# A change to a kernel

A Trainium2 kernel in raw Bass. Each change is traced through the code before it is run; then its result is given, and at the end why.

## The inputs

From the reference program:

~~~python
kernel_name = 'mk_macaron_d1_jaxref_r4_bab598'
_drawn_inputs = setup_inputs
def setup_inputs(seed: int=0):
    np.random.seed(seed)
    _w = jnp.asarray
    def _L0_attn_setup():
        import jax, jax.numpy as jnp
        import numpy as np
        import math
        HIDDEN = 512
        NUM_HEADS = 16
        HEAD_SIZE = HIDDEN // NUM_HEADS
        BATCH = 2
        SEQ = 512
        key = jax.random.key(seed)
        k_x, k_wq, k_bq, k_wo, k_bo = jax.random.split(key, 5)
        scale_in = 1.0 / math.sqrt(HIDDEN)
        return {'x': jax.random.normal(k_x, (BATCH, SEQ, HIDDEN), dtype=jnp.float32), 'Wqkv': jax.random.normal(k_wq, (HIDDEN, 3 * HIDDEN), dtype=jnp.float32) * scale_in, 'bqkv': jax.random.normal(k_bq, (3 * HIDDEN,), dtype=jnp.float32) * 0.01, 'Wo': jax.random.normal(k_wo, (HIDDEN, HIDDEN), dtype=jnp.float32) * scale_in, 'bo': jax.random.normal(k_bo, (HIDDEN,), dtype=jnp.float32) * 0.01}
    _L0_attn_in = _L0_attn_setup()
    def _L0_ffn_setup():
        import jax, jax.numpy as jnp
        import numpy as np
        B, S, D_IN, D_OUT = (4, 512, 512, 512)
        EPS = 1e-10
        key = jax.random.key(seed)
        kx, kw, kb = jax.random.split(key, 3)
        x = jax.random.normal(kx, (B, S, D_IN), dtype=jnp.float32)
        weight = jax.random.normal(kw, (D_OUT, D_IN), dtype=jnp.float32) * 0.02
        bias = jax.random.normal(kb, (D_OUT,), dtype=jnp.float32) * 0.02
        return {'x': x, 'weight': weight, 'bias': bias}
    _L0_ffn_in = _L0_ffn_setup()
    _d = {'L0_attn_x': _L0_attn_in['x'], 'L0_attn_Wqkv': _L0_attn_in['Wqkv'], 'L0_attn_bqkv': _L0_attn_in['bqkv'], 'L0_attn_Wo': _L0_attn_in['Wo'], 'L0_attn_bo': _L0_attn_in['bo'], 'L0_ffn_weight': _L0_ffn_in['weight'], 'L0_ffn_bias': _L0_ffn_in['bias']}
    _x0 = _d['L0_attn_x']
    _d['L0_attn_x'] = jax.random.normal(jax.random.fold_in(jax.random.key(seed), 1), (4, 1024, 512), dtype=_x0.dtype)
    del _x0
    return _d
def setup_inputs(seed=0):
    import zlib
    import numpy as np
    out = dict(_drawn_inputs(seed))
    spreads = {}
    factors = {'L0_attn_bqkv': 5.845, 'L0_attn_bo': 5.996}
    for name, (base, spread) in spreads.items():
        noise = np.random.default_rng([zlib.crc32(name.encode()), seed]).standard_normal(out[name].shape)
        drawn = base * np.exp(spread * noise) if base else spread * noise
        out[name] = jnp.asarray(drawn.astype(out[name].dtype))
    for name, factor in factors.items():
        out[name] = (out[name] * factor).astype(out[name].dtype)
    return out
~~~

## The kernel

This version passes the check below. Parts that the changes do not touch are left out, as marked.

~~~python
from contextlib import ExitStack
import concourse.bass as bass
from concourse import mybir
F32 = mybir.dt.float32
F32R = mybir.dt.float32r
BF16 = mybir.dt.bfloat16
ALU = mybir.AluOpType
ACT = mybir.ActivationFunctionType
AX = mybir.AxisListType.X
P = 128
B, S, D = 4, 1024, 512
HEADS, HD = 16, 32
TILES = S // P
KC = D // P
GROUPS = HEADS // 4
CW = 512
CHUNKS = S // CW
QPC = CW // P
SCALE = float(HD) ** -0.5
# ... lines 20 to 25 stand in the diff
STEPS = QPC + 2 * QPC
NSTEP = STEPS * GROUPS
NCH = CHUNKS * GROUPS
NO = 11
NX = 7
VG = GROUPS - 1
def step_of(i):
    c, kb = (0, i) if i < QPC else (1, i - QPC)
    return c, kb, max(0, P * kb - CW * c)
def diagonal(i):
    c, kb, _ = step_of(i)
    return kb >= QPC * c
def maxima(b, g, c):
    return [("A", b, g, QPC * c + r, kc) for r in range(QPC) for kc in range(c + 1)]
# ... lines 40 to 80 stand in the diff
    "T2.4 T1.7 F1.6 | A",
# ... lines 82 to 94 stand in the diff
    "V.6 | A",
    "V.7 | A",
# ... lines 97 to 138 stand in the diff
    " | | | W",
    " | | | W",
    "T1.0 | | | W",
    "T1.1 F1.0 B | | | W",
    "T1.2 F1.1 | | | W",
# ... lines 144 to 150 left out
    "T2.7 V.0 | A",
    "P | A",
    "P | A",
    "V.1 | A",
    "M V.2 | A | | W",
# ... lines 156 to 164 stand in the diff
DIRECT = 6
RAW = 4
KEPT = 3
class Slot:
    def __init__(self, b, step, row, rows):
        self.b, self.step, self.row = b, step, row
        self.whole, self.blocks, self.loads, weights = rows
        self.weights = [n for _, n in weights]
    def uses(self):
        return self.blocks + self.whole
def plan():
# ... lines 176 to 182 stand in the diff
        out = []
        for word in text.split():
            if word in nxt:
                u = next(nxt[word], None)
                if u is not None:
# ... lines 188 to 190 left out
            of = ended if kind in ("O", "T3", "F2", "X3") else b + 1
# ... lines 192 to 194 left out
            if kind in ("LV", "LO"):
                of = b
# ... lines 197 to 205 left out
    for b in range(B):
        first = FIRST_ROWS if b == 0 else GROUP0_ROWS
        last = LAST_ROWS if b == B - 1 else GROUP3_ROWS
        for n, text in enumerate(first + GROUP1_ROWS + GROUP2_ROWS + last):
            ended = b if last is LAST_ROWS and n >= STEPS * VG else b - 1
            own = b - 1 if first is FIRST_ROWS and n < STEPS else b
            slots.append(Slot(b, n, None, rows(text, own, ended)))
    slots += [Slot(B, None, q, rows(text, B, B - 1)) for q, text in enumerate(TAIL_ROWS)]
    return slots
# ... lines 215 to 232 stand in the diff
class Banks:
    def __init__(self):
        self.of, self.held, self.full, self.freed = {}, {}, {}, {}
        holder, at, full, freed = [None] * RING, 0, 0, 0
        def take(u, n):
            nonlocal at
            self.of[u], self.held[u] = [], []
            for i in range(n):
                self.of[u].append(at % RING)
                self.held[u].append(holder[at % RING])
                holder[at % RING] = (u, i)
                at += 1
        def use(u):
            nonlocal full, freed
# ... lines 247 to 253 stand in the diff
            use(("setup", k))
        for s in SLOTS:
            if s.step is not None:
                take(("S", s.b, s.step), 4)
# ... lines 258 to 265 stand in the diff
            return ctx.enter_context(nc.sbuf_tensor(name, shape, dt))
        def sem(name):
            return ctx.enter_context(nc.semaphore(name))
        xt = sb("xt", [P, NX, D])
        wfT = sb("wfT", [P, KC, D], F32R)
# ... lines 271 to 274 left out
        hn = sb("hn", [P, 2, D])
        v = sb("v", [P, TILES, D])
        vx = sb("vx", [P, TILES, P])
        kT = [sb(f"kT{n}", [P, 2, S], F32R) for n in range(2)]
        qT = [sb(f"qT{n}", [P, 2, S], F32R) for n in range(2)]
# ... lines 280 to 291 stand in the diff
        small = sb("small", [P, 8])
        st6 = sb("st6", [P, 3, 2, 6])
        mv = sb("mv", [P, 3, TILES, 2])
        ve = sb("ve", [P, 3, TILES])
# ... lines 296 to 313 stand in the diff
        w_kept = [sem(f"w_kept{n}") for n in range(len(WEIGHTS))]
        wqk_in, wv_in, wo_in = [sem(f"wqk_in{j}") for j in range(2)], sem("wv_in"), sem("wo_in")
        st_done = [sem(f"st_done{n}") for n in range(3)]
        mv_done = [sem(f"mv_done{n}") for n in range(3)]
        ve_done = [sem(f"ve_done{n}") for n in range(3)]
        rs_done = [sem(f"rs_done{n}") for n in range(3)]
        hn_done = [sem(f"hn_done{n}") for n in range(3)]
        xb_done = [sem(f"xb_done{n}") for n in range(3)]
        mcol_done = sem("mcol_done")
        x_in = [sem(f"x_in{t}") for t in range(NX)]
        x_out = [sem(f"x_out{t}") for t in range(NX)]
        mrow_in = [sem(f"mrow_in{c}") for c in range(CHUNKS)]
        set_wf, set_wo, set_b = sem("set_wf"), sem("set_wo"), sem("set_b")
        set_pool, set_dve, set_hb = sem("set_pool"), sem("set_dve"), sem("set_hb")
        set_act = sem("set_act")
        def full(u):
            return BANKS.full[u]
        def freed(u, i=0):
            return BANKS.freed[u] + i + 1
        def psum(u, i=0):
# ... lines 334 to 339 stand in the diff
            return b * GROUPS + g + 1
        def step(b, n):
            return b * NSTEP + n
        def blocks(u):
            return psum(u).rearrange("p (k n) -> p k n", k=KC)
# ... lines 345 to 350 left out
        def loaded(w):
            return x_in[XAT[w] % NX], 16 * (XAT[w] // NX + 1)
        def stored(w):
            return x_out[XAT[w] % NX], 16 * (XAT[w] // NX + 1)
        def taker(u):
# ... lines 356 to 361 stand in the diff
            _, b, t = u
            c, r = t // QPC, t % QPC
            at = [(b * NCH + CHUNKS * g + c) % NO for g in range(GROUPS)]
            runs, g = [], 0
            while g < GROUPS:
# ... lines 367 to 401 left out
        def _(sp):
            def load_x(w):
                kind, b, t = w
                if XAT[w] >= NX:
                    sp.wait_ge(x_out[XAT[w] % NX], 16 * (XAT[w] // NX))
                if kind == "X3":
                    sp.wait_ge(*stored(("X1", b, t)))
                sp.dma_start(x_tile(w), (x if kind == "X1" else xscr)[b, P * t:P * t + P, :])\
                    .then_inc(x_in[XAT[w] % NX], 16)
            def load_raw(n):
                w = WEIGHTS[n]
                if n >= RAW:
                    sp.wait_ge(w_split, n - RAW + 1)
                to = raw(n).rearrange("p (k n) -> p k n", k=KC) if w[0] == "QK" else raw(n)
                sp.dma_start(to, source(w)).then_inc(w_raw[n % RAW], 16)
            sp.dma_start(prob[:, 0, :, :], wf.rearrange("(k p) n -> p k n", p=P)).then_inc(set_wf, 16)
            load_x(("X1", 0, 0))
            sp.dma_start(hb[:, :], bf.partition_broadcast(P)).then_inc(set_b, 16)
            sp.dma_start(bo2[:, :], bo.partition_broadcast(P)).then_inc(set_b, 16)
            sp.dma_start(bqk[:, :], bqkv.rearrange("(k p) -> p k", p=P), allow_slow_non_contiguous=True).then_inc(set_b, 16)
# ... lines 422 to 424 left out
            sp.dma_start(v[:, 0:KC, :], wo.rearrange("(k p) n -> p k n", p=P)).then_inc(set_wo, 16)
# ... lines 426 to 429 left out
            def keep(n):
                sp.wait_ge(w_split, n + 1)
                sp.dma_start(wscr[n], home(WEIGHTS[n]).bitcast(F32)).then_inc(w_kept[n], 16)
            def load_qk(u):
                _, b, g, j, _ = u
# ... lines 435 to 437 left out
                sp.wait_ge(w_kept[n], 16)
                sp.wait_ge(ring_full, full(u))
                sp.dma_start(wqk[:, j, :, :, :].rearrange("p l k n -> p l (k n)").bitcast(F32), wscr[n])\
                    .then_inc(wqk_in[j], 16)
            def rows(u):
                _, b, g, c = u
                sp.wait_ge(ring_free, freed(u))
# ... lines 445 to 450 stand in the diff
                    load_x(w)
                elif kind == "LO":
                    sp.wait_ge(ring_full, full(("V", b, TILES - 1)))
                    for g in range(KC):
                        sp.wait_ge(w_kept[WAT["WO", g]], 16)
                        sp.dma_start(wvo[:, :, g, :].bitcast(F32), wscr[WAT["WO", g]]).then_inc(wo_in, 16)
                elif kind == "LV":
                    sp.wait_ge(ring_full, full(("O", b - 1, TILES - 1)))
                    for k in range(KC):
                        sp.wait_ge(w_kept[WAT["WV", k]], 16)
                        sp.dma_start(wvo[:, :, k, :].bitcast(F32), wscr[WAT["WV", k]]).then_inc(wv_in, 16)
            def store(u):
                kind, b, t = u
                w = xw(kind, b, t)
                if kind == "T2":
                    sp.wait_ge(xb_done[1], tile(b, t))
                    sp.dma_start(xscr[b, P * t:P * t + P, :], x_tile(w)).then_inc(x_out[XAT[w] % NX], 16)
                else:
                    sp.wait_ge(ring_free, freed(u))
                    sp.dma_start(out[b, P * t:P * t + P, :], x_tile(w)).then_inc(x_out[XAT[w] % NX], 16)
            for k, s in enumerate(SLOTS):
# ... lines 472 to 477 left out
                for n in SLOTS[k - 1].weights if k else []:
                    keep(n)
                    if n + RAW < len(WEIGHTS):
                        load_raw(n + RAW)
                for w in s.loads:
                    load(w)
# ... lines 484 to 489 stand in the diff
                if u[0] == "F2":
                    store(u)
            for n in range(NX):
                sp.wait_ge(x_out[n], 16 * len(XLOADS[n::NX]))
        @block.gpsimd
        def _(pool):
            nc.gpsimd.memset(ident[:, :], 0.0).then_inc(set_pool, 1)
            nc.gpsimd.memset(mask[:, :], 0.0).then_inc(set_pool, 1)
            nc.gpsimd.memset(ones[:, :], 1.0).then_inc(set_pool, 1)
            nc.gpsimd.memset(small[:, 4:5], -0.5).then_inc(set_pool, 1)
# ... lines 500 to 510 stand in the diff
            def weights(n):
                to = home(WEIGHTS[n])
                pool.wait_ge(w_hi, n + 1)
                nc.gpsimd.tensor_tensor(to[:, LO, :], raw(n), to[:, HI, :].bitcast(F32), ALU.subtract).then_inc(w_split, 1)
# ... lines 515 to 521 left out
            def add_bias(u):
                kind, b, t = u
                l = int(kind[1]) - 1
                to = x_tile(xw(kind, b, t))
                pool.wait_ge(hn_done[l], tile(b, t))
                if (l, b, t) == (1, 0, 0):
                    pool.wait_ge(ring_free, freed(("B", 0)))
                nc.gpsimd.tensor_tensor(to, to, (bo2 if l == 1 else hb)[:, :], ALU.add).then_inc(xb_done[l], 1)
            def split_output(u):
                _, b, t = u
                to = split_tile(u)
# ... lines 533 to 535 left out
                i.then_inc(o_split, 1)
            for k, s in enumerate(SLOTS):
# ... lines 538 to 544 left out
                if s.step is not None:
                    i = s.step % STEPS
                    if diagonal(i):
                        n = step(b, s.step)
                        off = step_of(i)[2]
                        part = prob[:, n % 2, :, off:off + P]
                        pool.wait_ge(s_exp, 4 * n + 4)
                        nc.gpsimd.affine_select(out=part, in_=part, compare_op=ALU.is_ge, fill=0.0, base=0,
                                                pattern=[[0, 4], [1, P]], channel_multiplier=-1).then_inc(masked, 1)
# ... lines 554 to 564 left out
        def _(dve):
# ... lines 566 to 583 left out
            def feedforward_weights():
                for k in range(KC):
                    dve.wait_ge(ring_full, 2 + k)
                    nc.vector.tensor_copy(wfT[:, k, :], psum(setup[1 + k])).then_inc(ring_free, 1)
                dve.wait_ge(set_b, 48)
                dve.wait_ge(set_pool, 6)
                for k in range(KC):
                    nc.vector.tensor_scalar(o[:, 0, P * k:P * k + P], ones[:, :], bqk[:, 2 * KC + k:2 * KC + k + 1], None,
                                            ALU.mult).then_inc(set_dve, 1)
            def stats(w, l):
                _, b, t = w
# ... lines 595 to 598 left out
            def normal(u):
# ... lines 600 to 602 left out
                if k >= 2:
                    dve.wait_ge(ring_full, full(TRANSPOSED[k - 2]))
                dve.wait_ge(rs_done[l], tile(b, t))
                nc.vector.tensor_scalar(hn[:, k % 2, :], x_tile(xw(kind, b, t)), mv[:, l, t, 0:1], rstd[:, l, t:t + 1],
                                        ALU.subtract, ALU.mult).then_inc(hn_done[l], 1)
            def low(u, dst, src, hi, first=None):
                dve.wait_ge(hi_done, split(u))
                if first is None:
                    i = nc.vector.tensor_tensor(dst, src, hi.bitcast(F32), ALU.subtract)
                else:
                    i = nc.vector.scalar_tensor_tensor(dst, src, first[0], hi.bitcast(F32), first[1], ALU.subtract)
                i.then_inc(ring_free, 1)
            def residual(u, l):
                kind, b, t = u
                dve.wait_ge(ring_full, full(u))
                to = x_tile(xw(kind, b, t))
                if l == 1:
                    dve.wait_ge(*loaded(xw(kind, b, t)))
                    nc.vector.tensor_tensor(to, psum(u), to, ALU.add).then_inc(ring_free, 1)
                else:
                    dve.wait_ge(xb_done[l], tile(b, t))
                    nc.vector.scalar_tensor_tensor(to, psum(u), small[:, 5:6], to, ALU.mult, ALU.add).then_inc(ring_free, 1)
# ... lines 625 to 654 stand in the diff
                    dve.wait_ge(ring_full, full(u))
                    nc.vector.tensor_tensor(bo2[:, :], psum(u), bo2[:, :], ALU.add).then_inc(ring_free, 1)
                elif kind == "A":
                    maximum(u)
                elif kind == "P":
                    _, b, g, j, c = u
                    to = (kT, qT)[j][g % 2][:, :, CW * c:CW * c + CW]
# ... lines 662 to 668 stand in the diff
                elif kind in ("T1", "T3"):
                    to = split_tile(taker(u))
# ... lines 671 to 690 stand in the diff
                        w = xw(*u)
                        dve.wait_ge(*loaded(w))
# ... lines 693 to 700 stand in the diff
                    use(u)
                for u in s.uses():
# ... lines 703 to 710 stand in the diff
            nc.scalar.activation(small[:, 6:7], ones[:, 0:1], ACT.Exp).then_inc(set_act, 1)
            nc.scalar.activation(small[:, 7:8], ones[:, 0:1], ACT.Identity).then_inc(set_act, 1)
            act.wait_ge(set_b, 48)
            def high(u):
                kind, b = u[0], u[1]
                act.wait_ge(ring_full, full(u))
                if kind == "P":
                    _, b, g, j, c = u
# ... lines 719 to 725 stand in the diff
                    at = HAT[taker(u)]
                    if at >= 2:
                        act.wait_ge(ring_full, full(HEAVY[at - 2]))
                    i = nc.scalar.activation(split_tile(taker(u))[:, HI, :, :], blocks(u), ACT.Identity)
                i.then_inc(hi_done, 1)
            def keep_values(u):
                _, b, t = u
                act.wait_ge(ring_full, full(u))
                if b and t == 0:
                    act.wait_ge(value_done, step(b - 1, STEPS * VG))
                parts = v_parts(b)
# ... lines 737 to 758 stand in the diff
                    act.wait_ge(w_kept[n - KEPT], 16)
                elif n == DIRECT + 1:
                    act.wait_ge(ring_full, full(("B", 0)))
                nc.scalar.activation(home(WEIGHTS[n])[:, HI, :], raw(n), ACT.Identity).then_inc(w_hi, 1)
            def high_output(u):
                _, b, t = u
# ... lines 765 to 771 stand in the diff
            def exponentials(b, n):
                off = step_of(n % STEPS)[2]
                at = step(b, n)
                for h in range(4):
                    nc.scalar.activation(prob[:, at % 2, h, off:CW], psum(("S", b, n), h)[:, off:CW], ACT.Exp, scale=SCALE)\
# ... lines 777 to 801 stand in the diff
                        high_output(u)
                for u in s.uses():
                    if u[0] == "P":
                        high(u)
# ... lines 806 to 810 left out
        def _(pe):
            def bank_free(u, i=0):
                if BANKS.held[u][i] is None:
                    return
                w, n = BANKS.held[u][i]
                if w[0] == "S":
# ... lines 817 to 822 stand in the diff
            pe.wait_ge(set_pool, 6)
            pe.wait_ge(set_dve, 1)
            nc.tensor.matmul(psum(setup[0])[:, 0:1], ones[:, :], small[:, 0:1], start=True, stop=True).then_inc(ring_full, 1)
            pe.wait_ge(set_dve, 6)
            for k in range(KC):
# ... lines 828 to 830 left out
                t.then_inc(ring_full, 1)
            pe.wait_ge(set_pool, 7)
            def products(u, left, right):
# ... lines 834 to 836 left out
                m.then_inc(ring_full, 1)
            def use(u):
# ... lines 839 to 841 left out
                if kind == "B":
# ... lines 843 to 846 left out
                    m.then_inc(ring_full, 1)
                elif kind in ("T1", "T2", "T3"):
# ... lines 849 to 852 left out
                    m.then_inc(ring_full, 1)
                elif kind in ("F1", "F2"):
                    turned = ("T" + ("1" if kind == "F1" else "3"), b, u[2])
                    pe.wait_ge(ring_free, freed(turned))
# ... lines 857 to 861 left out
                    m.then_inc(ring_full, 1)
                elif kind == "O":
                    t = u[2]
                    pe.wait_ge(wo_in, 16 * KC * min(b + 1, B - 1))
                    pe.wait_ge(o_split, OUTPUTS.index(u) + 1)
                    products(u, lambda x, k: split_tile(u)[:, x, k, :], lambda y, k: wvo[:, y, k, :])
                elif kind == "V":
                    t = u[2]
                    pe.wait_ge(ring_free, freed(("T2", b, t)))
# ... lines 871 to 875 left out
                elif kind == "P":
                    _, b, g, j, c = u
                    if g == 0:
                        pe.wait_ge(ring_free, freed(("T2", b, QPC * c + QPC - 1)))
                    if b or g:
                        pe.wait_ge(wqk_in[j], 16 * (group(b, g) - 1))
# ... lines 882 to 884 left out
                elif kind == "A":
                    _, b, g, qb, kc = u
                    c, r = qb // QPC, qb % QPC
                    n = CW if kc < c else max(2 * P, P * (r + 1))
                    pe.wait_ge(ring_free, freed(("P", b, g, Q_, c)))
                    for term, (x, y) in enumerate(((HI, HI), (LO, HI), (HI, LO))):
                        for h in range(4):
                            if term == 0:
                                bank_free(u, h)
                            row = slice(HD * h, HD * h + HD)
                            m = nc.tensor.matmul(psum(u, h)[:, 0:n], qT[g % 2][row, x, P * qb:P * qb + P],
                                                 kT[g % 2][row, y, CW * kc:CW * kc + n], start=(term == 0), stop=(term == 2))
                    m.then_inc(ring_full, 1)
# ... lines 898 to 908 stand in the diff
                off = min(off, 2 * P)
                u = ("S", b, n)
                for term, (x, y) in enumerate(((HI, HI), (LO, HI), (HI, LO))):
                    for h in range(4):
                        if term == 0:
                            bank_free(u, h)
                        row = slice(HD * h, HD * h + HD)
                        nc.tensor.matmul(psum(u, h)[:, off:CW], kT[g % 2][row, x, P * kb:P * kb + P],
                                         qT[g % 2][row, y, CW * c + off:CW * c + CW], start=(term == 0), stop=False)
                if kb == 0:
                    pe.wait_ge(mrow_in[c], 32 * group(b, g))
                for h in range(4):
                    row = slice(HD * h, HD * h + 2)
                    m = nc.tensor.matmul(psum(u, h)[:, off:CW], onesr[row, :], mneg[row, c, off:CW], start=False, stop=True)
                m.then_inc(s_full, 1)
            def values(b, n):
                g, i = n // STEPS, n % STEPS
                c, kb, off = step_of(i)
                at = step(b, n)
                if kb == 0 and at:
                    pe.wait_ge(accv_free, b * NCH + CHUNKS * g + c)
                if g == 0:
                    pe.wait_ge(v_done, VALUES["V", b, kb] + 1)
                if diagonal(i):
                    pe.wait_ge(masked, 2 * QPC * (b * GROUPS + g) + i % QPC + (QPC if c else 0) + 1)
                else:
                    pe.wait_ge(s_exp, 4 * at + 4)
                for h in range(4):
# ... lines 937 to 963 stand in the diff
_OUTS = [((4, 1024, 512), "float32")]
def kernel(**inputs):
    import numpy as _np
    import concourse.bacc as _bacc
# ... lines 968 to 982 left out
~~~

## The check

Each version is built for the chip and then run in the instruction-level simulator with its race detector on. The run must end, and the outputs must be finite and agree with the reference within bounds. A version can fail by a data race, a semaphore race, a deadlock, NaN or inf, wrong values, a read of memory that it has not written, or a refusal by the build. The simulator fills memory that was never written with NaN and refuses most reads of bytes that still belong to an earlier tile.

## Change 1, to the kernel above

~~~diff
--- before.py
+++ after.py
@@ -20,6 +20,7 @@
 EPS_LN = 1e-5
 EPS_FFN = 1e-10
 NEG = -1e30
+BIG = 3e38
 HI, LO = 0, 1
 K_, Q_ = 0, 1
 W_COLUMN = {K_: D, Q_: 0}
@@ -40,41 +41,41 @@
 def pieces(b, g):
     return [("P", b, g, K_, 0), ("P", b, g, Q_, 0), ("P", b, g, K_, 1), ("P", b, g, Q_, 1)]
 GROUP0_ROWS = (
-    "P | A | LO",
-    "P | A",
-    "M P | A",
-    "P | A | X3.0",
-    " | A | X3.1",
-    "O.0 | A | X3.2",
+    "C P | A | LO",
+    "N P | A",
+    "M P | A | X3.0",
+    "P | A | X3.1",
+    "C O.0 | A | X3.2",
     "O.1 | A",
-    "M T3.0 O.2 | A | X3.3",
-    "F2.0 | A",
+    "N T3.0 O.2 | A | X3.3",
+    "M F2.0 | A",
     "T3.1 O.3 | A | X3.4",
     "F2.1 | A",
-    "O.4 | A",
+    "T3.2 O.4 | A",
+    "F2.2 | A",
 )
 GROUP1_ROWS = (
+    "C P | A",
+    "N P | A",
+    "M P | A | X3.5",
     "P | A",
-    "T3.2 P | A",
-    "M P | A",
-    "P | A | X3.5",
-    "F2.2 | A",
-    "T3.3 O.5 | A | X3.6",
+    "C T3.3 O.5 | A | X3.6",
     "F2.3 | A",
-    "M T3.4 O.6 | A | X3.7",
-    "F2.4 | A",
+    "N T3.4 O.6 | A | X3.7",
+    "M F2.4 | A",
     "T3.5 O.7 | A",
-    "T3.6 F2.5 | A | LV",
-    "T3.7 F2.6 | A",
+    "T3.6 F2.5 | A",
+    "T3.7 F2.6 | A | LV",
+    "F2.7 | A",
 )
 GROUP2_ROWS = (
-    "P | A | X1.0",
-    "P | A | X1.1",
+    "C P | A | X1.0",
+    "N P | A | X1.1",
     "M P | A | X1.2",
-    "F2.7 T1.0 P | A | X1.3",
-    "T1.1 F1.0 | A | X1.4",
+    "T1.0 P | A | X1.3",
+    "C T1.1 F1.0 | A | X1.4",
     "T1.2 F1.1 | A | X1.5",
-    "T2.0 T1.3 F1.2 | A | X1.6",
+    "N T2.0 T1.3 F1.2 | A | X1.6",
     "M T2.1 T1.4 F1.3 | A | X1.7",
     "T2.2 T1.5 F1.4 | A",
     "T2.3 T1.6 F1.5 | A",
@@ -82,13 +83,13 @@
     "T2.5 F1.7 | A",
 )
 GROUP3_ROWS = (
-    "T2.6 P | A",
-    "T2.7 P | A",
+    "C T2.6 P | A",
+    "N T2.7 P | A",
     "M V.0 | A",
     "P | A",
-    "P | A",
+    "C P | A",
     "V.1 | A",
-    "V.2 | A",
+    "N V.2 | A",
     "M V.3 | A",
     "V.4 | A",
     "V.5 | A",
@@ -97,42 +98,42 @@
 )
 FIRST_ROWS = (
     "P | A",
-    "P | A | | W",
+    "N P | A | | W",
     "M P | A",
     "P | A | | W",
-    " | A",
+    "C | A",
     "V.4 | A | | W",
-    "V.5 | A",
-    "V.6 M | A | | W",
+    "N V.5 | A",
+    "M V.6 | A | | W",
     "V.7 | A",
     " | A | | W",
     " | A",
     " | A | | W",
 )
 LAST_ROWS = (
-    " | A",
-    " | A",
+    "C | A",
+    "N | A",
     "M | | X3.0",
     " | | X3.1",
-    " | | X3.2",
-    " | | X3.3",
-    "O.0",
-    "O.1",
+    "C | | X3.2",
+    "O.0 | | X3.3",
+    "N O.1",
     "T3.0 O.2 | | X3.4",
-    "F2.0 | | X3.5",
-    "T3.1 O.3",
+    "T3.1 F2.0",
+    "O.3 | | X3.5",
     "T3.2 F2.1",
+    "T3.3 F2.2",
 )
 TAIL_ROWS = (
-    "T3.3 F2.2 | | X3.6",
-    "F2.3 | | X3.7",
+    "C F2.3 | | X3.6",
+    " | | X3.7",
     "O.4",
     "O.5",
     "T3.4 O.6",
-    "F2.4",
     "T3.5 O.7",
-    "T3.6 F2.5",
-    "T3.7 F2.6",
+    "T3.6 F2.4",
+    "T3.7 F2.5",
+    "F2.6",
     "F2.7",
 )
 HEAD_ROWS = (
@@ -156,9 +157,6 @@
     "V.3 | A A A",
     " | A A | | W",
 )
-INVERT_BEFORE = {1: [0], 2: [1], 3: [2], 4: [3]}
-INVERT_FIRST = {5: [0], 6: [1], 7: [2], 8: [3]}
-INVERT_LAST = {5: [0, 1, 2, 3]}
 WEIGHTS = [("QK", 0, K_), ("QK", 0, Q_)] + [("WV", k) for k in range(KC)] + \
     [("QK", g, j) for g in (1, 2, 3) for j in (K_, Q_)] + [("WO", g) for g in range(KC)]
 WAT = {w: n for n, w in enumerate(WEIGHTS)}
@@ -176,7 +174,8 @@
     nxt = {
         "P": iter([u for b in range(B) for g in range(GROUPS) for u in pieces(b, g)]),
         "A": iter([u for b in range(B) for g in range(GROUPS) for c in range(CHUNKS) for u in maxima(b, g, c)]),
-        "M": iter([("M", b, g, c) for b in range(B) for g in range(GROUPS) for c in range(CHUNKS)]),
+        **{kind: iter([(kind, b, g, c) for b in range(B) for g in range(GROUPS) for c in range(CHUNKS)])
+           for kind in ("M", "N", "C")},
         "W": iter([("W", n) for n in range(len(WEIGHTS))]),
     }
     def words(text, b, ended):
@@ -215,18 +214,19 @@
 SLOTS = plan()
 USES = [u for s in SLOTS for u in s.uses()]
 assert len(USES) == len(set(USES))
-SPLIT = {u: n for n, u in enumerate([u for s in SLOTS for kinds in ("T1 T2 T3 M", "P") for u in s.uses()
+SPLIT = {u: n for n, u in enumerate([u for s in SLOTS for kinds in ("M N", "T1 T2 T3", "P") for u in s.uses()
                                      if u[0] in kinds.split()])}
+BLOCKS = {u: n for n, u in enumerate([u for u in USES if u[0] == "A"])}
 TRANSPOSED = [u for u in USES if u[0] in ("T1", "T2", "T3")]
 TURN = {u: n for n, u in enumerate(TRANSPOSED)}
 VALUES = {u: n for n, u in enumerate([u for u in USES if u[0] == "V"])}
 OUTPUTS = [u for u in USES if u[0] == "O"]
 HEAVY = [u for u in USES if u[0] in ("F1", "F2", "O")]
 HAT = {u: n for n, u in enumerate(HEAVY)}
-NORMALISED = [[u for n, s in enumerate(SLOTS) if n - (s.b < 0) == k for u in s.uses() if u in TURN]
+NORMALISED = [[u for n, s in enumerate(SLOTS) if n - (s.step is None) == k for u in s.uses() if u in TURN]
               for k in range(len(SLOTS))]
 SETUP_USES = 5
-RING = 6
+RING = 7
 XLOADS = [("X1", 0, t) for t in range(NX)] + [w for s in SLOTS for w in s.loads if w[0] in ("X1", "X3")]
 XAT = {w: n for n, w in enumerate(XLOADS)}
 assert len(XAT) == 2 * B * TILES
@@ -247,7 +247,7 @@
             take(u, 4 if u[0] == "A" else 1)
             full += 1
             self.full[u] = full
-            if u[0] != "V":
+            if u[0] not in ("A", "V"):
                 self.freed[u] = freed
                 freed += len(self.of[u])
         for k in range(SETUP_USES):
@@ -258,8 +258,6 @@
             for u in s.uses():
                 use(u)
 BANKS = Banks()
-REDUCED = {u: n for n, u in enumerate([(u, h) for u in USES if u[0] == "A" and u[4] == u[3] // QPC for h in range(4)])}
-REDUCED_AT = list(REDUCED)
 def macaron_kernel(nc, x, wqkv, bqkv, wo, bo, wf, bf, out):
     with ExitStack() as ctx:
         def sb(name, shape, dt=F32):
@@ -280,12 +278,12 @@
         mneg = sb("mneg", [P, CHUNKS, CW], F32R)
         prob = sb("prob", [P, 2, 4, CW])
         o = sb("o", [P, NO, CW])
-        rec = sb("rec", [P, CW])
-        junk = sb("junk", [P, 2, CW], BF16)
-        mask = sb("mask", [P, CW], BF16)
+        rall = sb("rall", [8, CW], F32R)
+        mask = sb("mask", [P, CW + P], BF16)
         ident = sb("ident", [P, P])
         ones = sb("ones", [P, P])
         onesr = sb("onesr", [P, P], F32R)
+        pick = sb("pick", [8, P], F32R)
         hb = sb("hb", [P, D])
         bo2 = sb("bo2", [P, D])
         bqk = sb("bqk", [P, 3 * KC])
@@ -296,18 +294,24 @@
         rstd = sb("rstd", [P, 3, TILES])
         mst = sb("mst", [P, 3, 4 * QPC])
         mcol = sb("mcol", [P, 4 * QPC])
+        ssum = sb("ssum", [P, 3, 4 * QPC])
+        msh = sb("msh", [P, 2, 4 * QPC])
+        rcol = sb("rcol", [P, 4 * QPC])
         mrow = sb("mrow", [4 * QPC, 2, 2, P], F32R)
+        rrow = sb("rrow", [4 * QPC, 2, P], F32R)
         wscr = nc.dram_tensor("weight_scratch", [len(WEIGHTS), P, 2, CW], F32, kind="Internal").ap()
         xscr = nc.dram_tensor("residual_scratch", [B, S, D], F32, kind="Internal").ap()
         bank = [ctx.enter_context(nc.psum_tensor(f"bank{n}", [P, CW], F32)) for n in range(8)]
-        accv, accs = bank[6], bank[7]
+        accv = bank[7]
         ring_full, ring_free, v_done = sem("ring_full"), sem("ring_free"), sem("v_done")
         hi_done = sem("hi_done")
         s_full, s_exp = sem("s_full"), sem("s_exp")
-        masked, step_used = sem("masked"), sem("step_used")
+        masked = sem("masked")
+        a_max, a_free, shift_done, shift_exp, inverse_done = (sem("a_max"), sem("a_free"), sem("shift_done"),
+                                                              sem("shift_exp"), sem("inverse_done"))
+        accv_free = sem("accv_free")
+        rall_in, pick_set = sem("rall_in"), sem("pick_set")
         value_done = sem("value_done")
-        accv_free, acc_free = sem("accv_free"), sem("acc_free")
-        rec_done, norm_done = sem("rec_done"), sem("norm_done")
         o_hi, o_split = sem("o_hi"), sem("o_split")
         w_hi, w_split = sem("w_hi"), sem("w_split")
         w_raw = [sem(f"w_raw{n}") for n in range(RAW)]
@@ -334,6 +338,8 @@
             return bank[BANKS.of[u][i]][:, :]
         def split(u):
             return SPLIT[u] + 1
+        def block_at(u, h=3):
+            return 4 * BLOCKS[u] + h + 1
         def tile(b, t):
             return b * TILES + t + 1
         def group(b, g):
@@ -356,6 +362,10 @@
             return ({"T1": "F1", "T3": "F2"}[u[0]], u[1], u[2])
         def split_tile(u):
             return hts[HAT[u] % 2]
+        def ended(u):
+            return (group(u[1], u[2]) - 1) * CHUNKS + u[3]
+        def before(b, g):
+            return (b, g - 1) if g else (b - 1, GROUPS - 1)
         def chunk(b, n):
             return o[:, (b * NCH + n) % NO, :]
         def output_runs(u):
@@ -445,6 +455,14 @@
                 for part in (HI, LO):
                     sp.dma_start(mneg[part:P:HD, c, :].bitcast(F32), mrow[:, c, part, :].bitcast(F32))\
                         .then_inc(mrow_in[c], 16)
+            def inverse_rows(u):
+                _, b, g, c = u
+                sp.wait_ge(ring_free, freed(u))
+                if ended(u):
+                    sp.wait_ge(ring_full, full(("C", b, g, c - 1) if c else ("C", *before(b, g), 1)))
+                for part in (HI, LO):
+                    sp.dma_start(rall[4 * part:4 * part + 4, :].bitcast(F32), rrow[:, part, :].bitcast(F32))\
+                        .then_inc(rall_in, 16)
             def load(w):
                 kind, b = w[0], w[1]
                 if kind in ("X1", "X3"):
@@ -484,6 +502,8 @@
                 for u in s.uses():
                     if u[0] == "M":
                         rows(u)
+                    elif u[0] == "N":
+                        inverse_rows(u)
                     elif u[0] == "P" and u[4] == CHUNKS - 1:
                         load_qk(u)
             for u in SLOTS[-1].uses():
@@ -500,11 +520,18 @@
             pool.wait_ge(set_pool, 4)
             nc.gpsimd.affine_select(out=ident[:, :], in_=ident[:, :], compare_op=ALU.not_equal, fill=1.0, base=0,
                                     pattern=[[-1, P]], channel_multiplier=1).then_inc(set_pool, 1)
-            nc.gpsimd.affine_select(out=mask[:, CW - P:CW], in_=mask[:, CW - P:CW], compare_op=ALU.is_ge, fill=NEG,
+            nc.gpsimd.affine_select(out=mask[:, CW:CW + P], in_=mask[:, CW:CW + P], compare_op=ALU.is_ge, fill=NEG,
                                     base=0, pattern=[[-1, P]], channel_multiplier=1).then_inc(set_pool, 1)
             pool.wait_ge(set_pool, 6)
             nc.gpsimd.memset(onesr[:, :].bitcast(F32), 1.0).then_inc(set_pool, 1)
             pool.wait_ge(set_pool, 7)
+            nc.gpsimd.memset(pick[:, :].bitcast(F32), 0.0).then_inc(pick_set, 1)
+            for part in (HI, LO):
+                pool.wait_ge(pick_set, part + 1)
+                to = pick[:, :].rearrange("p (h n) -> p h n", h=4)
+                nc.gpsimd.affine_select(out=to, in_=to.bitcast(F32), compare_op=ALU.not_equal, fill=1.0, base=-4 * part,
+                                        pattern=[[-1, 4], [0, HD]], channel_multiplier=1).then_inc(pick_set, 1)
+            pool.wait_ge(pick_set, 3)
             pool.wait_ge(set_b, 48)
             nc.gpsimd.tensor_scalar(hb[:, :], hb[:, :], 0.5, 0.0, ALU.mult, ALU.add).then_inc(set_hb, 1)
             pool.wait_ge(set_hb, 1)
@@ -625,30 +652,42 @@
             def maximum(u):
                 _, b, g, qb, kc = u
                 c, r = qb // QPC, qb % QPC
+                n, off = (CW, 0) if kc < c else (P * (r + 1), CW - P * r)
                 dve.wait_ge(ring_full, full(u))
                 for h in range(4):
                     at = 4 * h + r
-                    if kc < c:
-                        nc.vector.tensor_reduce(mst[:, 1, at:at + 1], psum(u, h), AX, ALU.max).then_inc(ring_free, 1)
-                        continue
-                    n = P * (r + 1)
-                    turn = REDUCED[u, h]
-                    if turn >= 2:
-                        dve.wait_ge(ring_free, freed(*REDUCED_AT[turn - 2]))
-                    nc.vector.tensor_tensor_reduce(junk[:, turn % 2, 0:n], psum(u, h)[:, 0:n], mask[:, CW - n:CW],
-                                                   1.0, -3e38, ALU.add, ALU.max, mst[:, 2 * c, at:at + 1])\
-                        .then_inc(ring_free, 1)
+                    nc.vector.tensor_tensor_reduce(psum(u, h)[:, 0:n], psum(u, h)[:, 0:n], mask[:, off:off + n],
+                                                   -SCALE, BIG, ALU.add, ALU.min, mst[:, c + kc, at:at + 1])\
+                        .then_inc(a_max, 1)
                 if u == maxima(b, g, 1)[-1]:
-                    dve.wait_ge(ring_free, freed(u, 3))
-                    nc.vector.tensor_tensor(mcol[:, :], mst[:, 1, :], mst[:, 2, :], ALU.max).then_inc(mcol_done, 1)
-            def invert(b, n, part):
-                if part == 0:
-                    dve.wait_ge(acc_free, b * NCH + n + 1)
-                at = slice(P * part, P * part + P)
-                nc.vector.reciprocal(rec[:, at], rec[:, at]).then_inc(rec_done, 1)
-                if part == 3:
-                    dve.wait_ge(rec_done, 4 * (b * NCH + n + 1))
-                    nc.vector.tensor_tensor(chunk(b, n), chunk(b, n), rec[:, :], ALU.mult).then_inc(norm_done, 1)
+                    dve.wait_ge(a_max, block_at(u))
+                    nc.vector.tensor_tensor(mcol[:, :], mst[:, 1, :], mst[:, 2, :], ALU.min).then_inc(mcol_done, 1)
+                    dve.wait_ge(mcol_done, group(b, g))
+                    for n in range(2):
+                        i = nc.vector.tensor_tensor(msh[:, n, :], mst[:, 1 + n, :], mcol[:, :], ALU.subtract)
+                    i.then_inc(shift_done, 1)
+            def inverse(u):
+                _, b, g, c = u
+                at = group(b, g)
+                if c == 0:
+                    dve.wait_ge(a_free, block_at(maxima(b, g, 0)[-1]))
+                    of = ssum[:, 0, :]
+                else:
+                    dve.wait_ge(shift_exp, at)
+                    nc.vector.tensor_tensor(msh[:, :, :], msh[:, :, :], ssum[:, 1:3, :], ALU.mult).then_inc(inverse_done, 1)
+                    dve.wait_ge(inverse_done, 4 * at - 2)
+                    nc.vector.tensor_tensor(msh[:, 0, :], msh[:, 0, :], msh[:, 1, :], ALU.add).then_inc(inverse_done, 1)
+                    dve.wait_ge(inverse_done, 4 * at - 1)
+                    of = msh[:, 0, :]
+                if ended(u):
+                    dve.wait_ge(ring_full, full(("N", b, g, c - 1) if c else ("N", *before(b, g), 1)))
+                nc.vector.reciprocal(rcol[:, :], of).then_inc(inverse_done, 1)
+            def scaled(u):
+                _, b, g, c = u
+                dve.wait_ge(accv_free, ended(u) + 1)
+                dve.wait_ge(ring_full, full(u))
+                of = chunk(b, CHUNKS * g + c)
+                nc.vector.tensor_tensor(of, psum(u), of, ALU.mult).then_inc(ring_free, 1)
             def use(u):
                 kind, b = u[0], u[1]
                 if kind == "B":
@@ -662,7 +701,11 @@
                     low(u, to[:, LO, :], psum(u), to[:, HI, :], (bias_of(j, g), ALU.add))
                 elif kind == "M":
                     c = u[3]
-                    low(u, mrow[:, c, LO, :], psum(u)[0:4 * QPC, 0:P], mrow[:, c, HI, :], (-1.0, ALU.mult))
+                    low(u, mrow[:, c, LO, :], psum(u)[0:4 * QPC, 0:P], mrow[:, c, HI, :], (1.0 / SCALE, ALU.mult))
+                elif kind == "N":
+                    low(u, rrow[:, LO, :], psum(u)[0:4 * QPC, 0:P], rrow[:, HI, :])
+                elif kind == "C":
+                    scaled(u)
                 elif kind == "T2":
                     at = slice(P * u[2], P * u[2] + P)
                     low(u, hT[:, LO, :, at], blocks(u), hT[:, HI, :, at])
@@ -671,20 +714,6 @@
                     low(u, to[:, LO, :, :], blocks(u), to[:, HI, :, :])
                 elif kind in ("F1", "O", "F2"):
                     residual(u, {"F1": 0, "O": 1, "F2": 2}[kind])
-            def inversions(s):
-                b = s.b
-                if s.step is not None:
-                    g, i = s.step // STEPS, s.step % STEPS
-                    if b or g:
-                        for part in INVERT_BEFORE.get(i, []):
-                            n = CHUNKS * g - 1
-                            invert(*((b, n) if n >= 0 else (b - 1, NCH - 1)), part)
-                    last = (b, g) == (B - 1, GROUPS - 1)
-                    for part in (INVERT_LAST if last else INVERT_FIRST).get(i, []):
-                        invert(b, CHUNKS * g, part)
-                elif b == B and s.row == 0:
-                    for part in range(4):
-                        invert(B - 1, NCH - 1, part)
             for k, s in enumerate(SLOTS):
                 for u in (SLOTS[k + 2].uses() if k + 2 < len(SLOTS) else []):
                     if u[0] == "T1":
@@ -693,8 +722,9 @@
                         stats(w, 0)
                 if k == 0:
                     feedforward_weights()
-                if s.b < B:
-                    inversions(s)
+                for u in s.uses():
+                    if u[0] == "N":
+                        inverse(u)
                 for u in NORMALISED[k]:
                     normal(u)
                 for u in s.uses():
@@ -703,8 +733,6 @@
                     if u[0] in ("F1", "O"):
                         dve.wait_ge(ring_free, freed(u))
                         stats(xw(*u), 1 if u[0] == "F1" else 2)
-                if s.b == B:
-                    inversions(s)
         @block.scalar
         def _(act):
             act.wait_ge(set_pool, 6)
@@ -719,7 +747,11 @@
                     i = nc.scalar.activation((kT, qT)[j][g % 2][:, HI, CW * c:CW * c + CW], psum(u), ACT.Identity,
                                              bias=bias_of(j, g))
                 elif kind == "M":
-                    i = nc.scalar.activation(mrow[:, u[3], HI, :], psum(u)[0:4 * QPC, 0:P], ACT.Identity, scale=-1.0)
+                    i = nc.scalar.activation(mrow[:, u[3], HI, :], psum(u)[0:4 * QPC, 0:P], ACT.Identity, scale=1.0 / SCALE)
+                elif kind == "N":
+                    if ended(u):
+                        act.wait_ge(rall_in, 32 * ended(u))
+                    i = nc.scalar.activation(rrow[:, HI, :], psum(u)[0:4 * QPC, 0:P], ACT.Identity)
                 elif kind == "T2":
                     i = nc.scalar.activation(hT[:, HI, :, P * u[2]:P * u[2] + P], blocks(u), ACT.Identity)
                 else:
@@ -737,22 +769,29 @@
                 for at, to in parts:
                     i = nc.scalar.activation(to[:, t, :], psum(u)[:, at], ACT.Identity)
                 i.then_inc(v_done, 1)
-            def evacuate_values(b, n):
-                at = b * NCH + n
+            def evacuate(u):
+                _, b, g, c = u
+                at = ended(u)
                 if at >= NO:
                     pb, pn = (at - NO) // NCH, (at - NO) % NCH
                     act.wait_ge(o_split, pb * TILES + QPC * (pn % CHUNKS + 1))
                 elif at == CHUNKS + 1:
                     for w in range(DIRECT, len(WEIGHTS)):
                         act.wait_ge(w_kept[w], 16)
-                act.wait_ge(value_done, step(b, n // 2 * STEPS + (QPC, STEPS)[n % 2]))
-                nc.scalar.activation(chunk(b, n), accv[:, :], ACT.Identity).then_inc(accv_free, 1)
-            def evacuate_sums(b, n):
-                at = b * NCH + n
-                act.wait_ge(step_used, step(b, n // 2 * STEPS + (QPC, STEPS)[n % 2]))
-                if at:
-                    act.wait_ge(norm_done, at)
-                nc.scalar.activation(rec[:, :], accs[:, :], ACT.Identity).then_inc(acc_free, 1)
+                act.wait_ge(value_done, step(b, g * STEPS + (STEPS if c else QPC)))
+                nc.scalar.activation(chunk(b, CHUNKS * g + c), accv[:, :], ACT.Identity).then_inc(accv_free, 1)
+            def block_sums(u):
+                _, b, g, qb, kc = u
+                c, r = qb // QPC, qb % QPC
+                n = CW if kc < c else P * (r + 1)
+                for h in range(4):
+                    at = 4 * h + r
+                    act.wait_ge(a_max, block_at(u, h))
+                    nc.scalar.activation(psum(u, h)[:, 0:n], psum(u, h)[:, 0:n], ACT.Exp, bias=mst[:, c + kc, at:at + 1],
+                                         scale=-1.0, accum_out=ssum[:, c + kc, at:at + 1]).then_inc(a_free, 1)
+                if u == maxima(b, g, 1)[-1]:
+                    act.wait_ge(shift_done, group(b, g))
+                    nc.scalar.activation(msh[:, :, :], msh[:, :, :], ACT.Exp, scale=-1.0).then_inc(shift_exp, 1)
             def high_weights(n):
                 act.wait_ge(w_raw[n % RAW], 16 * (n // RAW + 1))
                 if n >= DIRECT + KEPT:
@@ -765,7 +804,7 @@
                 at = HAT[u]
                 if at >= 2:
                     act.wait_ge(ring_full, full(HEAVY[at - 2]))
-                act.wait_ge(norm_done, b * NCH + (NCH - 1 if t < QPC else NCH))
+                act.wait_ge(ring_free, freed(("C", b, GROUPS - 1, t // QPC)))
                 for g, n, of in output_runs(u):
                     i = nc.scalar.activation(split_tile(u)[:, HI, g:g + n, :], of, ACT.Identity)
                 i.then_inc(o_hi, 1)
@@ -777,25 +816,21 @@
                         .then_inc(s_exp, 1)
             for k, s in enumerate(SLOTS):
                 b = s.b
-                ended = None
                 if s.step is not None:
-                    g, i = s.step // STEPS, s.step % STEPS
                     act.wait_ge(s_full, step(b, s.step) + 1)
                     if step(b, s.step) >= 2:
-                        act.wait_ge(step_used, step(b, s.step) - 1)
+                        act.wait_ge(value_done, step(b, s.step) - 1)
                     exponentials(b, s.step)
-                    if i == 0 and (b or g):
-                        n = CHUNKS * g - 1
-                        ended = (b, n) if n >= 0 else (b - 1, NCH - 1)
-                    if i == QPC:
-                        ended = (b, CHUNKS * g)
-                elif b == B and s.row == 0:
-                    ended = (B - 1, NCH - 1)
-                if ended is not None:
-                    evacuate_values(*ended)
-                    evacuate_sums(*ended)
                 for u in s.uses():
-                    if u[0] in ("T1", "T2", "T3", "M"):
+                    if u[0] in ("M", "N"):
+                        high(u)
+                    elif u[0] == "C":
+                        evacuate(u)
+                for u in s.uses():
+                    if u[0] == "A":
+                        block_sums(u)
+                for u in s.uses():
+                    if u[0] in ("T1", "T2", "T3"):
                         high(u)
                 for u in (SLOTS[k + 1].uses() if k + 1 < len(SLOTS) else []):
                     if u[0] == "O":
@@ -817,6 +852,8 @@
                     pe.wait_ge(s_exp, 4 * step(w[1], w[2]) + n + 1)
                 elif w[0] == "V":
                     pe.wait_ge(v_done, VALUES[w] + 1)
+                elif w[0] == "A":
+                    pe.wait_ge(a_free, block_at(w, n))
                 else:
                     pe.wait_ge(ring_free, freed(w, n))
             setup = [("setup", k) for k in range(SETUP_USES)]
@@ -898,11 +935,19 @@
                 elif kind == "M":
                     _, b, g, c = u
                     if c == 0:
-                        pe.wait_ge(ring_free, freed(maxima(b, g, 0)[-1], 3))
+                        pe.wait_ge(a_max, block_at(maxima(b, g, 0)[-1]))
                     else:
                         pe.wait_ge(mcol_done, group(b, g))
                     nc.tensor.transpose(psum(u)[0:4 * QPC, 0:P], mst[:, 0, :] if c == 0 else mcol[:, :], ident[:, :])\
                         .then_inc(ring_full, 1)
+                elif kind == "N":
+                    _, b, g, c = u
+                    pe.wait_ge(inverse_done, 4 * (group(b, g) - 1) + (4 if c else 1))
+                    nc.tensor.transpose(psum(u)[0:4 * QPC, 0:P], rcol[:, :], ident[:, :]).then_inc(ring_full, 1)
+                elif kind == "C":
+                    pe.wait_ge(pick_set, 3)
+                    pe.wait_ge(rall_in, 32 * (ended(u) + 1))
+                    nc.tensor.matmul(psum(u), pick[:, :], rall[:, :], start=True, stop=True).then_inc(ring_full, 1)
             def scores(b, n):
                 g, i = n // STEPS, n % STEPS
                 c, kb, off = step_of(i)
@@ -937,27 +982,15 @@
                     m = nc.tensor.matmul(accv[HD * h:HD * h + HD, off:CW], v_of(b, g, kb, h),
                                          prob[:, at % 2, h, off:CW], start=(kb == 0), stop=(kb == QPC * (c + 1) - 1))
                 m.then_inc(value_done, 1)
-            def sums(b, n):
-                g, i = n // STEPS, n % STEPS
-                c, kb, off = step_of(i)
-                at = step(b, n)
-                if kb == 0 and at:
-                    pe.wait_ge(acc_free, b * NCH + CHUNKS * g + c)
-                for h in range(4):
-                    m = nc.tensor.matmul(accs[HD * h:HD * h + HD, off:CW], ones[:, 0:HD], prob[:, at % 2, h, off:CW],
-                                         start=(kb == 0), stop=(kb == QPC * (c + 1) - 1))
-                m.then_inc(step_used, 1)
             for s in SLOTS:
                 b, n = s.b, s.step
                 if b == B and s.row == 0:
                     values(B - 1, NSTEP - 1)
-                    sums(B - 1, NSTEP - 1)
                 if n is not None:
                     scores(b, n)
                 if n is not None and step(b, n):
                     done = (b, n - 1) if n else (b - 1, NSTEP - 1)
                     values(*done)
-                    sums(*done)
                 for u in s.uses():
                     use(u)
 _INS = ["L0_attn_x", "L0_attn_Wqkv", "L0_attn_bqkv", "L0_attn_Wo", "L0_attn_bo", "L0_ffn_weight", "L0_ffn_bias"]
~~~

### Trace

1. Hunks in order.
- `BIG` is added. The row tables gain `C` and `N` words, and T3/F2/O/X3 words move.
- The `INVERT_*` tables go. `nxt` yields M, N and C, 16 each.
- `SPLIT` order becomes "M N", T, P. `BLOCKS` is new, `NORMALISED` shifts tail slots too, `RING` goes 6 to 7, and A leaves the `ring_free` count.
- `rec`, `junk` and bank `accs` go. `rall`, `pick`, `ssum`, `msh`, `rcol`, `rrow` arrive and `mask` widens.
- SP gains `inverse_rows`. Pool builds the new mask and `pick`.
- DVE: in-place `tensor_tensor_reduce`, `inverse`, `scaled`. ACT: `evacuate`, `block_sums`. PE: N transposes and C matmuls, with `sums` removed.

2. Arithmetic. `maximum` writes -SCALE*(s+mask) and reduces by min from 3e38, so `mst` = -SCALE*m. ACT evaluates exp(-out + mst) = exp(SCALE*(s-m)). A masked column gives exp(-1.8e29) = 0. M multiplies by 1/SCALE in both HI and LO, giving -m as before. `mcol` is the min, hence the total maximum. `msh` = exp(-(mst_n - mcol)) is at most 1, and `ssum[1:3]*msh` summed is the denominator. This closes.

3. Mask slice. Diagonal r=0: off 512, n 128, ending at 640. r=3: off 128, n 512, ending at 640. The triangle sits at 512:640. For `kc < c`, 0:512 is zeros. All of it is memset first. Only one input is PSUM and the output is fp32, which is legal for VectorE by the PSUM page of the Trainium skill.

4. Do the next group's A blocks overwrite `ssum` before N reads it? There are 96 A blocks. LAST holds 2, seven groups hold 12 each, and the head holds 5+3+2 = 10. So group g's last two blocks run at steps 0 and 1, and group g+1 starts at step 2. N(g,0) runs at step 1 and `inverse` precedes `maximum` in that DVE slot. ACT writes `ssum[:,0]` at step 2 only after an `a_max` that DVE raises later. N(g,1) runs at step 6, where A first touches row 1. `inverse` precedes `maximum` there too, so the margin is exact but ordered.

5. `mst`, `mcol`, `msh`. `mcol` forms at step 1 after `a_max`, and PE turns it at step 2. `msh` is written at step 1, exponentiated by ACT after `shift_done`, and read at step 6 after `shift_exp`. The next group's subtraction writes it twelve slots after step 1. ACT's bias reads of `mst` precede `a_free`, which PE has passed before the `ring_full` that releases the overwrite.

6. `inverse_done`: c=0 adds 1, c=1 adds 3. Group 1: PE waits 1, DVE waits 2 and 3, PE waits 4. Group 8: 29, 30, 31, 32. `rcol` is protected by the wait on the preceding N.

7. `rrow` and `rall`. ACT waits `rall_in` at 32*ended before rewriting HI, and the LO write follows `hi_done`. SP waits the previous C's `ring_full` before rewriting `rall`. PE waits 32*(ended+1), a full count. Could a second pair of DMAs fill the first's count? The previous-C wait forbids it. Rows 4h+r of 128 columns flatten into partition h, column 128r+p, matching how `mneg` is fed. `pick` has a 1 where p = 4*part+h, so the K=8 product is HI+LO broadcast over head h. The three Pool writes are serialised by `pick_set`, and PE waits for 3.

8. Chunk evacuation. C counts: 1 in FIRST, 2 in each of seven groups, 1 in TAIL, totalling 16. At step 4 `value_done` must reach 4. PE issues `values(3)` in that slot, ahead of C. At step 0 of the next group it must reach 12, and `values(11)` comes first. The next `values` with kb=0 waits `accv_free` 1, then 2. The tail issues the last `values` before row 0's C. `scaled` waits both `accv_free` and its product. `high_output` waits that C's `ring_free`, so normalisation is complete. For at=11, `o_split` 4 was met in GROUP1.

9. Removed `step_used`. On PE only `values` now reads the exponentials in `prob`, and `value_done` at step-1 covers the buffer of two steps before.

10. Ring of 7 with ACT running M and N before `block_sums`. In a slot S takes positions 0-3, A 4-7, then the whole units 8 onward. Position 7 reuses S's bank, freed by `s_exp`. M, N or C, first at 8, reuses S as well. A fourth unit at 11, such as F1.2 in "N T2.0 T1.3 F1.2", needs this slot's A head 0. ACT reaches `block_sums` before the T copies, so no cycle forms. S of the next slot needs `a_free`, already issued by ACT. In "A A A" head slots no M or N stands ahead of the sums.

11. `hi_done` order. ACT issues M/N, then T, then P, as `SPLIT` numbers them. C adds nothing. DVE may meet them in another order but only waits for thresholds.

12. Moved rows. Tail: T3.4 (row 4) is normalised at row 3, after O.4 in row 2. T3.7 (row 7) is normalised at row 6, after O.7 in row 5. In row 4 `high(T3.4)` waits for O.6 of the same row. O.6's high part was issued in row 3 and PE's O.6 does not need T3.4's release. LAST "T3.1 F2.0" waits for F2.0, which needs only T3.0 freed. X3.7 of batch 1 (load 31) waits for load 24's store, F2.0 at slot 8, before tail row 1. GROUP0 and GROUP1 keep 12 rows each, with T3.7 at 10 after O.7 at 8. The Pool placement lines are left out.

13. Space. 4096 bytes per partition go (`rec` 2048, `junk` 2048). 4224 come (2048+512+1024+256+192+128+64). The growth is 128 bytes, and the total cannot be formed from the printed lines. PSUM stays at banks 0-6 plus 7.

14. Operands. `rall` and `pick` are both F32R. `rrow` is rounded by ACT/DVE as `mrow` is. `accum_out` is fp32 in SBUF, and ScalarE reads and writes fp32 PSUM. Each bank passes from DVE to ACT by `block_at(u, h)`, so the two engines never share one.

15. Weighing. No printed line leaves an access unordered or a wait unmet. The riskiest new access is ACT's write of `ssum` for the next group beside `inverse`. It is closed by `act.wait_ge(a_max, block_at(u, h))` with `inverse` issued ahead of `maximum` in DVE's slot. Residual doubt lies in the omitted lines and the 128-byte growth. The forecast is a pass.

Verdict before the run: it passes the check (chance of passing: 80 in 100).

### Result

The version passed the check. It also gave the right result on a Trainium2 chip.

## Why change 1 passed

A near version was refused by the build:

~~~text
AssertionError: tensor_tensor: in0 and in1 cannot both be in PSUM; an instruction reads at most one non-scalar input from PSUM (copy one to SBUF first)
  line 590, in macaron_kernel: @block.vector
  line 735, in _: use(u)
  line 712, in use: scaled(u)
  line 694, in scaled: nc.vector.tensor_tensor(chunk(b, CHUNKS * g + c), accv[:, :], psum(u), ALU.mult).then_inc(ring_free, 1)
~~~

From that version to this one (the hunks that bear on the fault; one other is left out):

~~~diff
--- before.py
+++ after.py
@@ -310,4 +310,5 @@
         a_max, a_free, shift_done, shift_exp, inverse_done = (sem("a_max"), sem("a_free"), sem("shift_done"),
                                                               sem("shift_exp"), sem("inverse_done"))
+        accv_free = sem("accv_free")
         rall_in, pick_set = sem("rall_in"), sem("pick_set")
         value_done = sem("value_done")
@@ -684,13 +685,8 @@
             def scaled(u):
                 _, b, g, c = u
-                at = ended(u)
-                if at >= NO:
-                    pb, pn = (at - NO) // NCH, (at - NO) % NCH
-                    dve.wait_ge(o_split, pb * TILES + QPC * (pn % CHUNKS + 1))
-                elif at == CHUNKS + 1:
-                    for w in range(DIRECT, len(WEIGHTS)):
-                        dve.wait_ge(w_kept[w], 16)
+                dve.wait_ge(accv_free, ended(u) + 1)
                 dve.wait_ge(ring_full, full(u))
-                nc.vector.tensor_tensor(chunk(b, CHUNKS * g + c), accv[:, :], psum(u), ALU.mult).then_inc(ring_free, 1)
+                of = chunk(b, CHUNKS * g + c)
+                nc.vector.tensor_tensor(of, psum(u), of, ALU.mult).then_inc(ring_free, 1)
             def use(u):
                 kind, b = u[0], u[1]
@@ -774,4 +770,15 @@
                     i = nc.scalar.activation(to[:, t, :], psum(u)[:, at], ACT.Identity)
                 i.then_inc(v_done, 1)
+            def evacuate(u):
+                _, b, g, c = u
+                at = ended(u)
+                if at >= NO:
+                    pb, pn = (at - NO) // NCH, (at - NO) % NCH
+                    act.wait_ge(o_split, pb * TILES + QPC * (pn % CHUNKS + 1))
+                elif at == CHUNKS + 1:
+                    for w in range(DIRECT, len(WEIGHTS)):
+                        act.wait_ge(w_kept[w], 16)
+                act.wait_ge(value_done, step(b, g * STEPS + (STEPS if c else QPC)))
+                nc.scalar.activation(chunk(b, CHUNKS * g + c), accv[:, :], ACT.Identity).then_inc(accv_free, 1)
             def block_sums(u):
                 _, b, g, qb, kc = u
@@ -818,4 +825,6 @@
                     if u[0] in ("M", "N"):
                         high(u)
+                    elif u[0] == "C":
+                        evacuate(u)
                 for u in s.uses():
                     if u[0] == "A":
@@ -963,5 +972,5 @@
                 at = step(b, n)
                 if kb == 0 and at:
-                    pe.wait_ge(ring_free, freed(("C", b, g, 0) if c else ("C", *before(b, g), 1)))
+                    pe.wait_ge(accv_free, b * NCH + CHUNKS * g + c)
                 if g == 0:
                     pe.wait_ge(v_done, VALUES["V", b, kb] + 1)
~~~

The place most easily broken is the normalisation: value sums lie in PSUM bank `accv`, and the `C` matmul broadcasts the reciprocals into another PSUM bank. The near version multiplied them directly with `tensor_tensor(chunk(...), accv[:, :], psum(u), ALU.mult)`. The build refused it: in0 and in1 "cannot both be in PSUM". The rule comes from the message. The Trainium skill's PSUM page gives the same limit for VectorE and says the chip would read the second such input as zeros without an error.

Here `evacuate` first copies `accv` to SBUF on ScalarE, and `scaled` runs `tensor_tensor(of, psum(u), of, ALU.mult)`, with one PSUM input. The extra hop is ordered. ACT waits `value_done` at 4 or 12 steps into the group, then increments `accv_free`. DVE waits `accv_free` at `ended(u) + 1`. PE waits `b * NCH + CHUNKS * g + c` on it before a new chunk's first product overwrites the bank. The chunk-slot guards, `o_split` and `w_kept`, moved to ACT with the first write of `chunk`. A version with the copy but without those waits was not run.

The trace in hindsight. The forecast was right. Step 8 decided the ordering of the `accv` hop. Step 3 applied the one-PSUM-input rule only to `maximum`; step 14 never named `scaled`, where the near version broke it, though step 8 described its waits.

Several counts take half of the four batches. With `B` = 4 there are 16 groups, so M, N and C number 32 each, not 16 as steps 1 and 8 say. Step 8's sum is 1 in FIRST, 2 in each of fifteen groups and 1 in TAIL. Step 12's "X3.7 of batch 1 (load 31)" is X3.7 of batch 3, load 63, which waits for the store of load 56, F2.0 in LAST row 8. The orderings repeat in every group, so these slips do not change the verdict.

Step 8 is also false where it says "`o_split` 4 was met in GROUP1". PE waits for 4 before O.3, which stands in GROUP0 row 8; GROUP1 holds O.5 to O.7. The guard still holds.

Step 4's 96 blocks are false too: twelve in each of 16 groups make 192, which is 10 in the head, 12 in each of fifteen groups and 2 in LAST. Its ten head blocks rest partly on left-out rows. Step 12 leaves Pool placement to left-out lines. The result settles step 13's doubt: the 128 added bytes fit.

To carry over. When a change makes a VectorE product take a matmul result as its second factor, check that the other tensor input is not also in PSUM; if a copy to SBUF is put between, check the waits on both sides of that copy.
